# A change to a kernel

A Trainium2 kernel in raw Bass. Each change is traced through the code before it is run; then its result is given, and at the end why.

## The inputs

From the reference program:

~~~python
kernel_name = 'mk_gnn_preln_d4_gnn_r16_0a44e4'
~~~

The reference program's inputs, by name, type and shape:

~~~text
x: float32 [6250, 128]
src: int32 [200000]
dst: int32 [200000]
edge_type_8: int32 [200000]
edge_weight1: float32 [200000, 1]
L0_gnn_W: float32 [128, 256]
L0_gnn_b: float32 [128]
L1_gnn_W1: float32 [128, 128]
L1_gnn_b1: float32 [128]
L1_gnn_W2: float32 [128, 1]
L1_gnn_b2: float32 [1]
L1_gnn_W4: float32 [128, 128]
L1_gnn_b4: float32 [128]
L2_gnn_Wp: float32 [128, 128]
L2_gnn_bp: float32 [128]
L2_gnn_Wl: float32 [128, 128]
L2_gnn_bl: float32 [128]
L2_gnn_Wr: float32 [128, 128]
L3_gnn_weight: float32 [8, 128, 128]
L3_gnn_loop_weight: float32 [128, 128]
~~~

## The kernel

This version passes the check below. Parts that the changes do not touch are left out, as marked.

~~~python
import concourse.bass as bass
from concourse import mybir
from concourse.alu_op_type import AluOpType as ALU
from contextlib import ExitStack
import itertools
ACT = mybir.ActivationFunctionType
AXX = mybir.AxisListType.X
F32, I32, U32, BF16 = mybir.dt.float32, mybir.dt.int32, mybir.dt.uint32, mybir.dt.bfloat16
P = 128
TPG = 4
WIN = 64
CH = 4
NSLOT = 10
HP_SLOT = 7
HP_FIRST = 5
H3_SLOT = 5
NONE = 4
NONE_F = 3
PACK = 2
PACK_SHARE = 1168 / 1563
FIRST_SHARE = 880 / 1563
# ... lines 22 to 27 stand in the diff
MULTIPLY_STEP = 7
EARLY = 2
NQS = 3
NSR = 4
# ... lines 32 to 35 left out
        self.handle, self.value = handle, 0
    def up(self, by=1):
        self.value += by
        return self.value
def gnn_program(nc, ins, out):
    x_in = ins["x"]
    n_nodes, d = x_in.shape
    n_edges = ins["src"].shape[0]
    n_rel = ins["L3_gnn_weight"].shape[0]
    assert d == P
    nb = -(-n_nodes // P)
    npad = nb * P
    nt = -(-n_edges // P)
    ng = -(-nt // TPG)
    nr = -(-nt // P)
    npt = int(PACK_SHARE * nt + 1e-6) // TPG * TPG
    npg = npt // TPG
# ... lines 53 to 64 left out
    npg0 = npt0 // TPG
    bundle_of = {k: u for u, members in enumerate(bundles) for k in members}
    width_of = [bundle_w[bundle_of[k]] for k in range(npk)]
    place_of = [(k - bundles[bundle_of[k]][0]) * width_of[k] for k in range(npk)]
# ... lines 69 to 78 stand in the diff
    g_forms = [len(members) for members in g_bundles]
    chunks = [(c, min(CH, nb - c)) for c in range(0, nb, CH)]
    ready_at = [next((v for v, members in enumerate(g_bundles)
# ... lines 82 to 99 left out
    bundles3 = [list(range(k, min(len(packs3), k + per3))) for k in range(0, len(packs3), per3)]
    w3 = WIN3 * n_rel
# ... lines 102 to 104 left out
    with ExitStack() as ctx:
        def sb(name, shape, dt=F32):
            return ctx.enter_context(nc.sbuf_tensor(name, shape, dt))
        def sem(name):
            return Sem(ctx.enter_context(nc.semaphore(name)))
# ... lines 110 to 113 left out
        tab_pb = dram("tab_pb", (npad, P))
        tab_rel = dram("tab_rel", (npad * n_rel, P))
        dst_flat = dram("dst_flat", (nr * P * P,))
        parked = [dram("parked_rel", (P, nr * P), U32), dram("parked_wt", (P, nr * P))]
# ... lines 118 to 122 left out
        acc = sb("acc", [P, 2, npad])
# ... lines 124 to 126 left out
        spare = sb("rows", [P, HP_FIRST * hp_words])
        assert NSLOT * TPG * P <= HP_FIRST * hp_words
        rows = spare[:, 0:NSLOT * TPG * P].rearrange("p (a b c) -> p a b c", b=TPG, c=P)
        h3_words = TPG * H3 // 2
        rows_h3 = [spare[:, k * h3_words:(k + 1) * h3_words].bitcast(BF16).rearrange("p (t f) -> p t f", f=H3)
                   for k in range(H3_SLOT)]
# ... lines 133 to 139 stand in the diff
        win_node = sb("win_node", [P, ng])
        base_bint = sb("base_bint", [1, len(bundles) + len(g_bundles)], I32)
        col_node = sb("col_node", [P, len(bundles)])
        place = sb("place", [P, 2, P])
        third = sb("third", [P, nb * H3 // 2])
# ... lines 145 to 160 left out
        idx_rel = third[:, 0:rblk].bitcast(U32)
        wt = third[:, rblk:2 * rblk]
        wrel = third[:, 2 * rblk:2 * rblk + n_rel * P]
# ... lines 164 to 169 stand in the diff
        weights3 = acc[:, 1, :].rearrange("p (q c) -> p q c", c=SLOTS3 * n_rel)
        tmp_words = sb("tmp", [P, 4 * CH * P])
        tmp = tmp_words[:, :].rearrange("p (s b f) -> p s b f", s=4, f=P)
# ... lines 173 to 179 left out
        at = NSR * P // 2 + n_late
        iota_late = tmp_words[:, at:at + n_key // 2].bitcast(mybir.dt.int16)
        pairs_late = tmp_words[:, at + n_key // 2:at + 3 * (n_key // 2)].bitcast(BF16).rearrange("p (s k) -> p s k", s=2)
        idx_late = tmp_words[:, at + n_key // 2:at + n_key // 2 + n_late].bitcast(U32)
        assert at + 3 * (n_key // 2) <= 4 * CH * P
        turned_words = sb("turned_words", [P, max(2 * CH * P + nt3, NQS * n_key // 2)])
# ... lines 186 to 198 stand in the diff
        sum3 = wsum[:, 0:P]
        out3 = gsum[0:SLOTS3, 0:P]
        oneh = sb("oneh", [P, NONE_F, TPG, P])
# ... lines 202 to 217 left out
        ones = sb("ones", [P, P])
        iota_b = sb("iota_b", [P, P])
# ... lines 220 to 234 left out
        ps = [ctx.enter_context(nc.psum_tensor(f"ps{i}", [P, 512], F32)) for i in range(8)]
# ... lines 236 to 238 left out
        far3_banks = ps[5:8]
# ... lines 240 to 249 left out
        s_h = sem("s_h")
# ... lines 251 to 253 left out
        s_node = sem("s_node")
        s_relu = sem("s_relu")
        s_tab = [sem(f"s_tab{i}") for i in range(3)]
        s_tabh = sem("s_tabh")
        s_zero = sem("s_zero")
        s_row = [sem(f"s_row{i}") for i in range(max(NSLOT, HP_SLOT))]
        s_one = sem("s_one")
        s_onecol = sem("s_onecol")
        s_scat = sem("s_scat")
        s_add = sem("s_add")
# ... lines 264 to 283 left out
        s_key3 = sem("s_key3")
        s_key3T = sem("s_key3T")
# ... lines 286 to 291 left out
        s_sum3 = sem("s_sum3")
        s_rels3 = sem("s_rels3")
        s_out3 = sem("s_out3")
        s_place3 = sem("s_place3")
        s_put3 = sem("s_put3")
# ... lines 297 to 302 stand in the diff
        s_lo = sem("s_lo")
        s_park = sem("s_park")
        s_late = sem("s_late")
# ... lines 306 to 308 left out
        gen_sems = [{k: ctx.enter_context(nc.semaphore(f"g{layer}_{k}")) for k in
# ... lines 310 to 314 left out
        f_src, f_dst, f_rel = (scratch[:, i * rblk:(i + 1) * rblk] for i in range(4, 7))
# ... lines 316 to 319 left out
        tail = full_tiles - body
# ... lines 321 to 336 left out
        tiles = [min(TPG, nt - g * TPG) for g in range(ng)]
# ... lines 338 to 342 left out
        def rows_of(tab, c, m):
            return tab[c * P:(c + m) * P, :].rearrange("(b p) f -> p b f", p=P)
        plan = []
        bank_free, bank_held = {}, set()
        turn_at = {"bank": 0, "first": 0, "of": 6}
# ... lines 348 to 366 left out
        def node_up(count=1):
            return s_node.up(count)
        def x_up(c, count=1):
# ... lines 370 to 413 left out
        n_nmr = {}
# ... lines 415 to 421 left out
        def plan_pre(layer, i, c, m, early=False):
            if c not in n_nmr:
                yield from plan_stats(layer, i, c, m)
            h_at[c] = s_h.up()
            plan.append(("ln_h", dict(layer=layer, i=i, c=c, m=m, nmr=n_nmr[c], x=x_now.get(c, 0), tr=h_tr.get(c, 0),
# ... lines 427 to 433 stand in the diff
            plan_turn(c, m, slot)
            yield
            if layer == 1:
                k, free = take_bank()
# ... lines 438 to 441 left out
                plan.append(("p_out", dict(c=c, m=m, slot=slot, bank=k, mm=mm, stage=stage_free.get(slot, 0), relu=r,
                                           node=node_up())))
                give_bank(k, s_relu, r)
                stage_free[slot] = s_tab[slot].up(16 * 2)
            elif layer == 2:
                k, free = take_bank()
# ... lines 448 to 549 left out
        def plan_chunk(layer, i, c, m, added=0, gen=0, early=False):
# ... lines 551 to 553 left out
        def rounds(chains):
            chains, running = list(chains), []
            while chains or running:
                if chains:
                    running.append(chains.pop(0))
                running = [r for r in running if next(r, "end") != "end"]
                yield
# ... lines 561 to 563 left out
        def plan_edges_in():
# ... lines 565 to 567 left out
            for v in range(len(edge_maps)):
                for b0 in range(0, nr, CH):
                    k, free = take_bank()
# ... lines 571 to 583 left out
        win["total"] = s_prepT.up()
        win["all"] = s_prep.up()
# ... lines 586 to 599 stand in the diff
                    return
                sl = g % slots
                n_row[g] = s_row[sl].up(16 * tiles[g])
                plan.append(("gather", dict(layer=layer, g=g, slot=sl, free=slot_free.get(sl))))
# ... lines 604 to 607 left out
            n_group, n_gturn, n_gadd = {}, {}, {}
            tails, far_tails = [], {}
            def scatter(g):
                v = g_bundle_of[g]
                n_scat[g] = s_scat.up()
                slot_free[g % slots] = (s_scat, n_scat[g])
                first, last = g == g_bundles[v][0], g == g_bundles[v][-1]
                banks = 3 if layer == 3 else 2
                if first:
# ... lines 617 to 623 stand in the diff
            def finish_far(v, scat):
                st = dict(layer=layer, v=v, sums=sums, scat=scat, lo=s_glo.up(), free=n_gturn.get(v - 1, 0))
# ... lines 626 to 717 left out
            def plan_dense3():
# ... lines 719 to 721 left out
                def finish(u):
                    width = len(bundles3[u]) * w3
                    st = dict(u=u, width=width, slots=width // n_rel, cev=s_cev3.value, mult=s_mult3.up(), sum=s_sum3.up(),
                              rels=s_rels3.up(), out=s_out3.up(), place=s_place3.up(), put=s_put3.up(), sum_free=n_sum.get(u - 1, 0),
                              rels_free=n_rels.get(u - 1, 0), out_free=n_out.get(u - 1, 0), put_free=n_put.get(u - 1, 0),
                              put2=n_put.get(u - 2, 0), add_free=n_add.get(u - 1, 0))
                    n_mult[u], n_sum[u], n_rels[u], n_out[u], n_put[u] = (st[k] for k in ("mult", "sum", "rels", "out", "put"))
                    for q0 in range(0, nb, MULTIPLY_STEP):
                        plan.append(("mult3", dict(st, q0=q0, q1=min(nb, q0 + MULTIPLY_STEP))))
                        yield MULTIPLY_STEP * 400.0
                    for part in ("sum3", "rels3", "out3", "put3"):
                        plan.append((part, st))
                        yield 2000.0 if part == "rels3" else 0.0
                    plan.append(("add3", dict(u=u, put=n_put[u], add=s_add.value)))
                    n_add[u] = s_add.up()
                    yield 0.0
                for i in range(nt3 + NQ3 - 1):
# ... lines 739 to 745 stand in the diff
                        u, (t0, n) = k // per3, packs3[k]
                        n_cnt3[t] = s_count3.up()
                        plan.append(("count3", dict(i=t, pair=n_pair3[t], bank=2 * (k % 2), half=half, start=t == t0,
                                                    stop=t == t0 + n - 1, free=n_cev3.get(k - 2, 0) if t == t0 else 0)))
                        cost = 1700.0 + next(running, 0.0)
                        if t == t0 + n - 1:
                            n_cev3[k] = s_cev3.up()
                            plan.append(("evict3", dict(place=(k % per3) * w3, bank=2 * (k % 2), half=half, done=n_cnt3[t],
                                                        mult=n_mult.get(u - 1, 0) if k % per3 == 0 else 0)))
# ... lines 755 to 795 left out
            if layer == 0:
                for g in range(g0, min(g0 + 2, ng)):
# ... lines 798 to 803 stand in the diff
            if layer == 1:
                steps = ((1, expand), (4, scatter), (2, hidden), (2, gates), (0, gather), (0, fetch_window), (3, onehot),
# ... lines 806 to 818 left out
            by_pack = [(r, i, c, m) for (i, (c, m)), r in zip(enumerate(chunks), chunk_at) if layer == 2 and r is not None]
            running, first_bundle = [], g_bundle_of[g0]
# ... lines 821 to 827 stand in the diff
                for behind, step in steps:
                    if 0 <= turn - behind < ng - g0:
                        step(g0 + turn - behind)
                free = not dense3_left and next(self_steps, "end") == "end"
                for waiting, n_ready in ((by_group, first_bundle + len(n_gadd)), (by_pack, len(n_added))):
                    if free and waiting and len(running) < (0, 1, 2, 2)[layer] and n_ready >= waiting[0][0]:
                        _, i, c, m = waiting.pop(0)
# ... lines 835 to 871 left out
        def plan_general(layer, sums, g0):
            plan.append(("general", dict(layer=layer, sums=sums, g0=g0, add=s_add.value, gen=s_gen.up(),
                                         tab=[s.value for s in s_tab])))
        for layer in range(4):
            plan_edges(layer)
# ... lines 877 to 889 stand in the diff
                    chains += [plan_split(2, c, m, split_ready[c]) for c, m in chunks if c in taken]
                interleave(chains)
# ... lines 892 to 895 left out
        gen_one = rows[:, 3, :, :]
        gen_pd = rows[:, 5, :, :]
# ... lines 898 to 904 stand in the diff
            with e.Fori(lo, hi) as g:
                cols = bass.ds(g * TPG, TPG)
                rel, node = dst_rel[:, cols], win_node[:, bass.ds(g, 1)]
# ... lines 908 to 912 left out
                e.drain()
# ... lines 914 to 917 left out
                e.drain()
# ... lines 919 to 987 left out
        def sync_program(sp):
# ... lines 989 to 1008 left out
            for kind, st in plan:
# ... lines 1010 to 1032 left out
                                 ).then_inc(s_cld[u % 2].handle, 16)
                elif kind == "keys3":
# ... lines 1035 to 1040 stand in the diff
                    sp.dma_start(idx_rel, parked[0][:, :]).then_inc(s_late.handle, 16)
                    sp.dma_start(wt, parked[1][:, :]).then_inc(s_late.handle, 16)
                    sp.dma_start(wrel.rearrange("p (r o) -> p r o", r=n_rel),
                                 ins["L3_gnn_weight"].rearrange("r i o -> i r o")).then_inc(s_late.handle, 16)
                elif kind == "ln_h" and st["layer"] == 1:
# ... lines 1046 to 1051 stand in the diff
                    n = (H3, 0, 3 * P)[st["layer"]]
                    sp.dma_start(rows_of(tab_h3[st["layer"] // 2], c, m), h3[:, c:c + m, 0:n]).then_inc(s_tabh.handle, 16)
                elif kind == "p_out":
                    c, m, slot = st["c"], st["m"], st["slot"]
                    sp.wait_ge(s_relu.handle, st["relu"])
                    sp.dma_start(rows_of(tab_hp[:, 0:P], c, m), stage[:, slot, 0:m, :]).then_inc(s_tab[slot].handle, 16)
                    sp.wait_ge(s_node.handle, st["node"])
                    sp.dma_start(rows_of(tab_pb, c, m), stage2[:, slot, 0:m, :]).then_inc(s_tab[slot].handle, 16)
                elif kind == "rel":
                    b, sl = st["b"], st["sl"]
                    rel_rows = tab_rel.rearrange("(n r) f -> n (r f)", r=n_rel)
                    sp.wait_ge(s_relu.handle, st["relu"])
                    sp.wait_ge(s_node.handle, st["node"])
                    sp.dma_start(rel_rows[b * P:(b + 1) * P, :], stage_rel[:, sl, :]).then_inc(s_tab[sl].handle, 16)
                elif kind == "edges_begin" and st["layer"] == 2:
                    sp.wait_ge(s_tabh.handle, st["tabh"])
# ... lines 1068 to 1099 left out
        def gpsimd_program(pool):
# ... lines 1101 to 1112 left out
            for kind, st in plan:
                if kind == "windows":
                    pool.wait_ge(s_prep.handle, st["start"])
                elif kind == "edges_begin":
                    pool.wait_ge(s_tabh.handle, st["tabh"])
                    for k in range(3):
                        if st["tab"][k]:
                            pool.wait_ge(s_tab[k].handle, st["tab"][k])
                    if st["layer"] == 2:
                        pool.wait_ge(s_lo.handle, st["lo"])
                    elif st["layer"] == 3:
                        pool.wait_ge(s_late.handle, s_late.value)
                elif kind == "gather":
                    g = st["g"]
                    table, idx = tables[st["layer"]]
                    sl = st["slot"]
                    to = (rows_h3, rows_hp, rows_h3, rows_at)[st["layer"]][sl]
                    n = table.shape[1]
                    if st["free"]:
                        pool.wait_ge(st["free"][0].handle, st["free"][1])
                    for t in range(tiles[g]):
# ... lines 1134 to 1139 stand in the diff
                    pool.iota(iota_late, [[1, n_key]], base=0, channel_multiplier=0).then_inc(s_iota_late.handle, 1)
                elif kind == "late":
# ... lines 1142 to 1144 left out
                elif kind == "clear":
                    pool.wait_ge(s_prep.handle, st["all"])
                    pool.memset(acc[:, :, :], 0.0).then_inc(s_zero.handle, 1)
                elif kind == "post_mm" and st["layer"] == 0:
# ... lines 1149 to 1152 left out
                    pool.memset(acc[:, 0:2, c * P:(c + m) * P], 0.0).then_inc(s_zero.handle, 1)
                elif kind == "general":
                    flag = outside_flag(pool, st["layer"])
# ... lines 1156 to 1159 left out
        def scalar_program(act):
# ... lines 1161 to 1166 left out
            for kind, st in plan:
# ... lines 1168 to 1278 left out
                elif kind == "sum3":
                    act.wait_ge(s_mult3.handle, st["mult"])
                    if st["rels_free"]:
                        act.wait_ge(s_rels3.handle, st["rels_free"])
                    act.copy(sum3[:, 0:st["width"]], ps[4][:, 0:st["width"]]).then_inc(s_sum3.handle, 1)
                elif kind == "out3":
# ... lines 1285 to 1287 left out
                    act.copy(out3[0:st["slots"], :], ps[4][0:st["slots"], P:2 * P]).then_inc(s_out3.handle, 1)
                elif kind == "far_out":
                    n_part = P + 1 if st["sums"] == 2 else P
                    act.wait_ge(s_scat.handle, st["scat"])
                    if st["free"]:
# ... lines 1293 to 1298 stand in the diff
                    act.wait_ge(s_hid.handle, st["hid"])
                    if st["gate"]:
# ... lines 1301 to 1306 left out
                    if st["one"]:
                        act.wait_ge(s_one.handle, st["one"])
                    act.activation(gate[:, sl, 0:m], zed[:, sl, 0:m], ACT.Sigmoid, bias=b2[:, 0:1]
                                   ).then_inc(s_gate.handle, 1)
                elif kind == "general" and st["layer"] == 1:
                    flag = outside_flag(act, st["layer"])
                    with act.If(flag):
                        general_scalar(act, st["layer"])
        def vector_program(dve):
# ... lines 1316 to 1324 left out
            for kind, st in plan:
# ... lines 1326 to 1389 left out
                    dve.tensor_copy(stage_rel[:, sl, half:2 * half], node_banks[st["bank"][1]][:, 0:half]
                                    ).then_inc(s_node.handle, 1)
# ... lines 1392 to 1395 left out
                    dve.tensor_copy(to[:, c:c + m], node_banks[st["bank"]][:, 0:m]).then_inc(s_node.handle, 1)
# ... lines 1397 to 1460 left out
                elif kind == "onehot":
                    g = st["g"]
                    m = tiles[g]
                    if st["scat"]:
                        dve.wait_ge(s_scat.handle, st["scat"])
                    if st["layer"] == 1:
                        dve.wait_ge(s_gate.handle, st["gate"])
                    if st["layer"] in (1, 3):
                        for t in range(m):
                            col = g * TPG + t
# ... lines 1471 to 1473 left out
                        last.then_inc(s_one.handle, 1)
                    else:
                        cols = slice(g * TPG, g * TPG + m)
# ... lines 1477 to 1482 stand in the diff
                    i, slot = st["i"], st["i"] % NQ3
                    if st["count"]:
# ... lines 1485 to 1490 stand in the diff
                elif kind == "put3":
                    if st["put2"]:
                        dve.wait_ge(s_put3.handle, st["put2"])
                    n = st["slots"]
                    dve.tensor_scalar(place[0:n, st["u"] % 2, 0:WIN], iota_b[0:n, 0:WIN], col_node3[0:n, st["u"]:st["u"] + 1], None,
                                      ALU.is_equal).then_inc(s_place3.handle, 1)
                elif kind == "add3":
                    u = st["u"]
                    dve.wait_ge(s_put3.handle, st["put"])
                    dve.wait_ge(s_add.handle, st["add"])
                    start = dve.value_load(base3_int[0:1, u:u + 1], min_val=0, max_val=npad - WIN)
                    a = acc[:, 0, bass.ds(start, WIN)]
                    dve.tensor_tensor(out=a, in0=a, in1=ps[4][:, 2 * P:2 * P + WIN], op=ALU.add).then_inc(s_add.handle, 1)
# ... lines 1504 to 1577 left out
                    dve.tensor_tensor(out=v, in0=v, in1=rows_hp[st["slot"]][:, 0:m, 0:P], op=ALU.subtract
                                      ).then_inc(s_diff.handle, 1)
# ... lines 1580 to 1604 left out
        def vector_windows(dve, st):
# ... lines 1606 to 1692 left out
            dve.tensor_tensor(out=key[:, :], in0=key[:, :], in1=f_in, op=ALU.mult).then_inc(s_prep.handle, 1)
            dve.tensor_scalar(gi, gd, 0.0, None, ALU.is_ge).then_inc(s_prep.handle, 1)
            dve.wait_ge(s_prep.handle, n + 4)
            dve.tensor_scalar(key[:, :], key[:, :], 1.0, None, ALU.subtract).then_inc(s_prep.handle, 1)
# ... lines 1697 to 1703 left out
            dve.wait_ge(s_prepT.handle, st["total"])
            dve.tensor_scalar(outside[:, :], ps_t[0][0:1, 0:1], -1.0, float(n_edges + npt * P), ALU.mult, ALU.add
                              ).then_inc(s_prep.handle, 1)
            dve.wait_ge(s_prep.handle, st["all"])
# ... lines 1708 to 1713 stand in the diff
            first_row, first_col = rows3()
            n_packs = len(packs3)
            at = 8 * nt3
# ... lines 1717 to 1722 left out
            dve.drain()
# ... lines 1724 to 1729 left out
            dve.drain()
            for u, members in enumerate(bundles3):
                dve.tensor_scalar(base[:, u:u + 1], pack_abs[:, members[0]:members[0] + 1], float(npad - WIN), None, ALU.min)
            dve.drain()
            for u, members in enumerate(bundles3):
                a, b = members[0], members[-1] + 1
                nodes = first_col[:, u * SLOTS3:u * SLOTS3 + (b - a) * WIN3].rearrange("p (k w) -> p k w", w=WIN3)
                for w in range(WIN3):
# ... lines 1738 to 1743 stand in the diff
            k = t = 0
            for n, end in PACKS3:
# ... lines 1746 to 1749 left out
            dve.drain().then_inc(s_key3.handle, 1)
# ... lines 1751 to 1754 left out
            dve.drain()
# ... lines 1756 to 1758 left out
            dve.wait_ge(s_key3T.handle, st["spread"])
# ... lines 1760 to 1763 left out
            dve.drain()
            dve.tensor_scalar(f_in, f_key, 0.0, None, ALU.is_ge)
            dve.drain()
            dve.scalar_tensor_tensor(out=f_in, in0=f_key, scalar=float(WIN3), in1=f_in, op0=ALU.is_lt, op1=ALU.mult)
            dve.scalar_tensor_tensor(out=f_rel, in0=f_key, scalar=float(n_rel), in1=f_rel, op0=ALU.mult, op1=ALU.add)
            dve.drain()
            dve.scalar_tensor_tensor(out=f_rel, in0=f_blk, scalar=float(w3), in1=f_rel, op0=ALU.mult, op1=ALU.add)
            dve.tensor_reduce(out=n_inside3[:, :], in_=f_in, axis=AXX, op=ALU.add)
            dve.drain()
# ... lines 1773 to 1783 stand in the diff
            v = node_banks[st["bank"]][:, 0:m * P].rearrange("p (b f) -> p b f", f=P)
            dve.wait_ge(s_mm.handle, st["mm"])
            if layer == 0:
                dve.wait_ge(s_h.handle, st["read"])
                dve.tensor_tensor(out=xc, in0=v, in1=xc, op=ALU.add).then_inc(s_node.handle, 1)
                dve.wait_ge(s_node.handle, st["first"])
                dve.tensor_tensor(out=xc, in0=xc, in1=bcast(bias0, m), op=ALU.add).then_inc(s_node.handle, 1)
            elif layer == 1:
# ... lines 1792 to 1795 left out
                dve.wait_ge(s_node.handle, st["first"])
                dve.wait_ge(s_h.handle, st["read"])
# ... lines 1798 to 1845 left out
        def tensor_program(pe):
# ... lines 1847 to 1855 left out
            for kind, st in plan:
# ... lines 1857 to 1916 left out
                elif kind == "post_mm":
# ... lines 1918 to 1920 left out
                    if st["free"]:
                        pe.wait_ge(st["free"][0].handle, st["free"][1])
                    for j in range(m):
                        col = acc[:, 0, (c + j) * P:(c + j + 1) * P]
# ... lines 1925 to 1930 left out
                elif kind == "edges_begin":
                    pe.wait_ge(s_node.handle, st["node"])
# ... lines 1933 to 1935 left out
                        pe.wait_ge(s_lo.handle, st["lo"])
                elif kind == "keys3":
# ... lines 1938 to 1949 stand in the diff
                    pe.wait_ge(s_pair3.handle, st["pair"])
                    if st["free"]:
                        pe.wait_ge(s_cev3.handle, st["free"])
# ... lines 1953 to 1956 left out
                elif kind == "mult3":
                    q0, q1, width = st["q0"], st["q1"], st["width"]
                    if q0 == 0:
# ... lines 1960 to 1965 stand in the diff
                        last.then_inc(s_mult3.handle, 1)
                elif kind == "rels3":
# ... lines 1968 to 1970 left out
                    by_rel = sum3[:, 0:st["width"]].rearrange("p (c r) -> p c r", r=n_rel)
# ... lines 1972 to 1975 left out
                elif kind == "put3":
                    n = st["slots"]
                    pe.wait_ge(s_place3.handle, st["place"])
                    pe.wait_ge(s_out3.handle, st["out"])
                    if st["add_free"]:
# ... lines 1981 to 1986 stand in the diff
                    pe.wait_ge(s_row[slot].handle, st["row"])
                    if st["first"] and st["add"]:
                        pe.wait_ge(s_add.handle, st["add"])
# ... lines 1990 to 2001 left out
                    last.then_inc(s_scat.handle, 1)
# ... lines 2003 to 2065 left out
                        general_tensor(pe, st["layer"], st["sums"])
# ... lines 2067 to 2091 left out
~~~

## The check

Each version is built for the chip and then run in the instruction-level simulator with its race detector on. The run must end, and the outputs must be finite and agree with the reference within bounds. A version can fail by a data race, a semaphore race, a deadlock, NaN or inf, wrong values, a read of memory that it has not written, or a refusal by the build. The simulator fills memory that was never written with NaN and refuses most reads of bytes that still belong to an earlier tile.

## Change 1, to the kernel above

~~~diff
--- before.py
+++ after.py
@@ -22,6 +22,7 @@
 BUNDLE = 128
 PACKS3 = ((4, 36), (2, 76), (1, 148))
 WIN3, SLOTS3, NQ3 = 2, 16, 3
+HEAD_END, HEAD_WIN, HEAD_SPAN, HEAD_BATCH = 66, 16, 11, 4
 SPAN = 108
 MARGIN = 64
 H3 = 3 * 128 + 4
@@ -69,10 +70,18 @@
     wmax = max(bundle_w)
     nt3 = PACKS3[-1][1]
     ng3 = nt3 // TPG
+    heads = []
+    while not heads or heads[-1][-1] < HEAD_END - 1:
+        a = heads[-1][-1] + 1 if heads else ng3
+        n = max([m for m in range(1, HEAD_END - a + 1) if n_nodes * (2 * a + m) * m * TPG * TPG <= HEAD_SPAN * nt * nt] + [1])
+        heads.append(list(range(a, a + n)))
+    head_of = {g: e for e, members in enumerate(heads) for g in members}
+    head_batches = [list(range(e, min(len(heads), e + HEAD_BATCH))) for e in range(0, len(heads), HEAD_BATCH)]
+    nth = HEAD_END * TPG
     g_bundles = []
     while not g_bundles or g_bundles[-1][-1] < ng - 1:
         a = g_bundles[-1][-1] + 1 if g_bundles else 0
-        end = min(e for e in (ng3, npg0, npg, ng) if e > a)
+        end = min(e for e in (HEAD_END, npg0, npg, ng) if e > a)
         n = max(1, max([m for m in range(1, end - a + 1) if 2 * n_nodes * (a + m) * m * TPG * TPG <= SPAN * nt * nt] + [1]))
         g_bundles.append(list(range(a, a + n)))
     g_bundle_of = {g: v for v, members in enumerate(g_bundles) for g in members}
@@ -133,7 +142,6 @@
         rows_at = [rows[:, k, :, :] for k in range(NSLOT)]
         stage = spare[:, 0:2 * CH * P].rearrange("p (s b f) -> p s b f", s=2, f=P)
         stage2 = spare[:, 2 * CH * P:4 * CH * P].rearrange("p (s b f) -> p s b f", s=2, f=P)
-        stage_rel = spare[:, 0:3 * n_rel * P].rearrange("p (s f) -> p s f", s=3)
         rest2 = spare[:, 4 * CH * P:6 * CH * P].rearrange("p (s b f) -> p s b f", s=2, f=P)
         idx_src = sb("idx_src", [P, rblk], U32)
         dst_rel = sb("dst_rel", [P, rblk])
@@ -164,6 +172,8 @@
         at3 = 2 * rblk + n_rel * P
         iota3 = third[:, at3:at3 + nb * w3]
         pairs3 = third[:, at3 + nb * w3:at3 + (1 + NQ3) * nb * w3].rearrange("p (s k) -> p s k", s=NQ3)
+        stage_rel = third[:, at3 + nb * w3:at3 + nb * w3 + 3 * n_rel * P].rearrange("p (s f) -> p s f", s=3)
+        assert at3 + nb * w3 + 3 * n_rel * P <= nb * H3 // 2
         at3 += (1 + NQ3) * nb * w3
         srow3 = third[:, at3:at3 + NQ3 * P].rearrange("p (s r) -> p s r", s=NQ3)
         assert at3 + NQ3 * P <= nb * H3 // 2
@@ -186,13 +196,15 @@
         hT = turned_words[:, 0:2 * CH * P].rearrange("p (s e) -> p s e", s=2)
         hid = hT
         pairs = turned_words[:, 0:NQS * n_key // 2].bitcast(BF16).rearrange("p (s k) -> p s k", s=NQS)
-        key3 = sb("key3", [P, nt3])
+        base_head = sb("base_head", [1, len(heads)], I32)
+        sums_head = tmp_words[:, 0:2 * HEAD_BATCH * P].rearrange("p (s w) -> p s w", s=2)
         src_row3 = turned_words[:, 2 * CH * P:2 * CH * P + nt3]
         col_node3 = sb("col_node3", [SLOTS3, len(bundles3)])
         base3_int = sb("base3_int", [1, len(bundles3)], I32)
         n_inside3 = sb("n_inside3", [P, 1])
         outside3 = sb("outside3", [1, 1], I32)
         key = sb("key", [P, npt])
+        key3 = key[:, 0:nth]
         rest0 = key[:, 0:2 * CH * P].rearrange("p (s b f) -> p s b f", s=2, f=P)
         wsum = sb("wsum", [BUNDLE, P + 2])
         gsum = sb("gsum", [P, P + 2])
@@ -297,6 +309,9 @@
         s_glo = sem("s_glo")
         s_gev = sem("s_gev")
         s_gturn = sem("s_gturn")
+        s_hsum = sem("s_hsum")
+        s_hrel = sem("s_hrel")
+        s_idxh = sem("s_idxh")
         s_clean = sem("s_clean")
         s_part = sem("s_part")
         s_sub = sem("s_sub")
@@ -427,7 +442,7 @@
                                       read=h_read.get(c, 0), pack=h_pack["n"], store=list(h_kept), h=h_at[c])))
             x_read[c] = h_at[c]
             del n_nmr[c]
-            if layer == 1:
+            if layer in (1, 3):
                 s_tabh.up(16)
             yield
             slot = EARLY if early else next(turn_slots) % 2
@@ -586,14 +601,67 @@
         plan.append(("windows", win))
         slot_free = {slot: (s_park, s_park.value) for slot in range(H3_SLOT)}
         taken = set()
+        n_scat_head = {}
+        def plan_heads(rel):
+            slot_free.clear()
+            n_copy, n_put, tails = {}, {}, []
+            plan.append(("heads_begin", dict(tabh=s_tabh.value, node=s_node.value)))
+            def scatter(g, one, row):
+                e = head_of[g]
+                first, last = g == heads[e][0], g == heads[e][-1]
+                n_scat_head[g] = s_scat.up()
+                slot_free[g % NSLOT] = (s_scat, n_scat_head[g])
+                plan.append(("scatter_h", dict(g=g, slot=g % NSLOT, bank=e % 3, first=first, last=last, one=one, row=row,
+                                               copy=n_copy.get(e - 3, 0), put=n_put.get(e - 3, 0))))
+                if last:
+                    k, at = e // HEAD_BATCH, e % HEAD_BATCH
+                    n_copy[e] = s_hsum.up()
+                    plan.append(("sum_h", dict(bank=e % 3, half=k % 2, at=at, scat=n_scat_head[g],
+                                               rel=n_rel_h.get(k - 2, 0) if at == 0 else 0)))
+                    if e == head_batches[k][-1]:
+                        tails.append(finish(k))
+            n_rel_h = {}
+            def finish(k):
+                members = head_batches[k]
+                n_rel_h[k] = s_hrel.up()
+                bank = members[-1] % 3
+                plan.append(("rels_h", dict(half=k % 2, n=len(members), bank=bank, copy=n_copy[members[-1]])))
+                yield
+                for j, e in enumerate(members):
+                    plan.append(("add_h", dict(e=e, j=j, bank=bank, rel=n_rel_h[k], add=s_add.value)))
+                    s_add.up()
+                n_put[members[-1]] = s_add.value
+            n_row, n_one = {}, {}
+            for g in range(ng3, HEAD_END + 1):
+                if g < HEAD_END:
+                    n_row[g] = s_row[g % NSLOT].up(16 * tiles[g])
+                    plan.append(("gather_h", dict(g=g, slot=g % NSLOT, free=slot_free.get(g % NSLOT))))
+                    n_one[g] = s_one.up()
+                    plan.append(("onehot_h", dict(g=g, scat=n_scat_head.get(g - NONE_F, 0))))
+                next(rel, None)
+                if g % 3:
+                    next(rel, None)
+                for tail in [t for t in tails]:
+                    if next(tail, "end") == "end":
+                        tails.remove(tail)
+                if g > ng3:
+                    scatter(g - 1, n_one[g - 1], n_row[g - 1])
+            for tail in tails:
+                for _ in tail:
+                    pass
+            for _ in rel:
+                pass
         def plan_edges(layer):
             taken.clear()
             slots = (H3_SLOT, HP_SLOT, H3_SLOT, NSLOT)[layer]
-            if layer:
+            if layer in (1, 2):
                 slot_free.clear()
-            g0 = (npg0, 0, npg, ng3)[layer]
+            g0 = (npg0, 0, npg, HEAD_END)[layer]
             sums = 2 if layer < 2 else 1
             n_row, n_one, n_scat = {}, {}, {}
+            if layer == 3:
+                n_scat.update(n_scat_head)
+                added_before = s_add.value
             n_bc, n_pw, n_oneT, n_expand, n_hid, n_z, n_gate = ({} for _ in range(7))
             def gather(g):
                 if g in n_row:
@@ -617,7 +685,7 @@
                     for _ in far_tails.pop(v - banks, ()):
                         pass
                 plan.append(("scatter", dict(layer=layer, g=g, v=v, slot=g % slots, sums=sums, one=n_one[g], row=n_row[g],
-                                             first=first, last=last, add=n_gadd.get(v - banks, 0))))
+                                             first=first, last=last, add=n_gadd.get(v - banks, added_before if layer == 3 else 0))))
                 if last:
                     far_tails[v] = (finish3 if layer == 3 else finish_far)(v, n_scat[g])
                     tails.append(far_tails[v])
@@ -739,7 +807,8 @@
                     cost = 0.0
                     if i < nt3:
                         n_pair3[i] = s_pair3.up()
-                        plan.append(("pair3", dict(i=i, count=n_cnt3.get(i - NQ3, 0), pair=n_pair3[i])))
+                        plan.append(("pair3", dict(i=i, count=n_cnt3.get(i - NQ3, 0), pair=n_pair3[i],
+                                                   tab=[s.value for s in s_tab])))
                     t = i - NQ3 + 1
                     if t >= 0:
                         k = pack3_of[t]
@@ -798,6 +867,9 @@
                     gather(g)
                 plan.append(("clear", dict(all=win["all"])))
                 s_zero.up()
+            if layer == 3:
+                for g in range(g0, g0 + 3):
+                    gather(g)
             plan.append(("cleared", dict(zero=s_zero.value)))
             if layer:
                 plan_general(layer, sums, g0)
@@ -821,7 +893,7 @@
             self_steps = plan_late_self() if layer == 3 else iter(())
             per_turn, credit = pack_cost / (ng - g0) / (0.8 if layer == 3 else 0.9 if layer == 1 else 1.0), 0.0
             if layer == 2:
-                plan.append(("keys3", dict(rows=s_key3.up(), spread=s_key3T.up(), total=s_key3T.up())))
+                plan.append(("keys3", dict(rows=s_key3.up(), spread=s_key3T.up(), total=s_key3T.up(), heads=s_key3.up(4))))
             dense3_left = layer == 3
             for turn in range(turns):
                 tails[:] = [tail for tail in tails if next(tail, "end") != "end"]
@@ -877,13 +949,29 @@
             if layer == 2:
                 left = [(i, c, m) for i, (c, m) in enumerate(chunks) if c not in taken]
                 updates = rounds([plan_post(2, i, c, m, s_add.value, s_gen.value) for i, c, m in left])
-                def when_updated(i, c, m):
-                    while c not in n_nmr:
-                        next(updates)
-                    yield from plan_pre(3, i, c, m)
                 ahead = [(i, c, m) for i, (c, m) in enumerate(chunks) if c in taken]
-                for _ in rounds([when_updated(*chunk) for chunk in ahead + left]):
+                chains = [plan_pre(3, i, c, m) for i, c, m in ahead + left]
+                waiting, n_h = [c for _, c, _ in ahead + left], 0
+                def relations():
+                    for k in range(len(chains) + 1):
+                        if k < len(chains):
+                            next(chains[k])
+                            yield k
+                        if k:
+                            for _ in chains[k - 1]:
+                                yield k
+                            yield k
+                turn_at["first"], turn_at["of"] = 0, 3
+                rel, at = relations(), 0
+                while n_h < len(chains):
                     next(updates, None)
+                    if waiting[n_h] in n_nmr:
+                        next(chains[n_h])
+                        n_h += 1
+                    if at < n_h - 1:
+                        at = next(rel)
+                plan_heads(rel)
+                turn_at["first"], turn_at["of"] = 0, 6
             else:
                 chains = [plan_chunk(layer, i, c, m, s_add.value, s_gen.value) for i, (c, m) in enumerate(chunks) if c not in taken]
                 if layer == 1:
@@ -898,7 +986,7 @@
         gen_bank = ps[6]
         def outside_flag(eng, layer):
             flag = outside3 if layer == 3 else outside
-            return eng.value_load(flag[0:1, 0:1], min_val=0, max_val=n_edges + (npt + nt3) * P)
+            return eng.value_load(flag[0:1, 0:1], min_val=0, max_val=n_edges + (npt + nth) * P)
         def general_vector(e, layer, sums, lo, hi, in_packs):
             q = gen_sems[layer]
             idx = tables[layer][1]
@@ -1035,6 +1123,7 @@
                     sp.wait_ge(s_park.handle, s_park.value)
                     sp.wait_ge(s_count.handle, s_count.value)
                     sp.dma_start(tmp_words[:, 0:nt3].bitcast(U32), parked[0][:, 0:nt3]).then_inc(s_idx3.handle, 16)
+                    sp.dma_start(idx_head, parked[0][:, nt3:nth]).then_inc(s_idxh.handle, 16)
                 elif kind == "late":
                     sp.wait_ge(s_pack.handle, st["pack"])
                     sp.wait_ge(s_park.handle, s_park.value)
@@ -1046,6 +1135,10 @@
                     c, m = st["c"], st["m"]
                     sp.wait_ge(s_h.handle, st["h"])
                     sp.dma_start(rows_of(tab_hp[:, P:2 * P], c, m), h[:, c:c + m, :]).then_inc(s_tabh.handle, 16)
+                elif kind == "ln_h" and st["layer"] == 3:
+                    c, m = st["c"], st["m"]
+                    sp.wait_ge(s_h.handle, st["h"])
+                    sp.dma_start(rows_of(tab_pb, c, m), h[:, c:c + m, :]).then_inc(s_tabh.handle, 16)
                 elif kind == "split_lo":
                     c, m = st["c"], st["m"]
                     sp.wait_ge(s_lo.handle, st["lo"])
@@ -1134,6 +1227,17 @@
                         col = g * TPG + t
                         pool.indirect_dma_start(out=to[:, t, 0:n], out_offset=None, in_=table[:, :],
                                                 in_offset=bass.IndirectOffsetOnAxis(ap=idx[:, col:col + 1], axis=0)
+                                                ).then_inc(s_row[sl].handle, 16)
+                elif kind == "heads_begin":
+                    pool.wait_ge(s_tabh.handle, st["tabh"])
+                elif kind == "gather_h":
+                    g, sl = st["g"], st["slot"]
+                    if st["free"]:
+                        pool.wait_ge(st["free"][0].handle, st["free"][1])
+                    for t in range(tiles[g]):
+                        col = g * TPG + t
+                        pool.indirect_dma_start(out=rows_at[sl][:, t, :], out_offset=None, in_=tab_pb[:, :],
+                                                in_offset=bass.IndirectOffsetOnAxis(ap=idx_src[:, col:col + 1], axis=0)
                                                 ).then_inc(s_row[sl].handle, 16)
                 elif kind == "iota_late":
                     pool.wait_ge(s_node.handle, st["node"])
@@ -1293,6 +1397,14 @@
                         act.wait_ge(s_gturn.handle, st["free"])
                     at = 0 if st["layer"] == 1 else 2 * P
                     act.copy(gsum[:, 0:n_part], far_banks[st["v"] % 2][:, at:at + n_part]).then_inc(s_glo.handle, 1)
+                elif kind == "heads_begin":
+                    act.wait_ge(s_node.handle, st["node"])
+                elif kind == "sum_h":
+                    at = st["at"] * P
+                    act.wait_ge(s_scat.handle, st["scat"])
+                    if st["rel"]:
+                        act.wait_ge(s_hrel.handle, st["rel"])
+                    act.copy(sums_head[:, st["half"], at:at + P], far3_banks[st["bank"]][:, 0:P]).then_inc(s_hsum.handle, 1)
                 elif kind == "gates":
                     g = st["g"]
                     m, sl = tiles[g], g % 2
@@ -1477,6 +1589,25 @@
                         dve.tensor_tensor(out=onehb[:, g % NONE, 0:m, :], in0=iota_b[:, :].unsqueeze(1).to_broadcast([P, m, P]),
                                           in1=dst_rel[:, cols].unsqueeze(2).to_broadcast([P, m, P]), op=ALU.is_equal
                                           ).then_inc(s_one.handle, 1)
+                elif kind == "heads_begin":
+                    dve.wait_ge(s_late.handle, s_late.value)
+                elif kind == "onehot_h":
+                    g = st["g"]
+                    if st["scat"]:
+                        dve.wait_ge(s_scat.handle, st["scat"])
+                    for t in range(tiles[g]):
+                        col = g * TPG + t
+                        last = dve.tensor_scalar(oneh[:, g % NONE_F, t, :], iota_b[:, :], key3[:, col:col + 1], wt[:, col:col + 1],
+                                                 ALU.is_equal, ALU.mult)
+                    last.then_inc(s_one.handle, 1)
+                elif kind == "add_h":
+                    e, at = st["e"], P + st["j"] * HEAD_WIN
+                    dve.wait_ge(s_hrel.handle, st["rel"])
+                    dve.wait_ge(s_add.handle, st["add"])
+                    start = dve.value_load(base_head[0:1, e:e + 1], min_val=0, max_val=npad - HEAD_WIN)
+                    a = acc[:, 0, bass.ds(start, HEAD_WIN)]
+                    dve.tensor_tensor(out=a, in0=a, in1=far3_banks[st["bank"]][:, at:at + HEAD_WIN], op=ALU.add
+                                      ).then_inc(s_add.handle, 1)
                 elif kind == "keys3":
                     vector_keys3(dve, st)
                 elif kind == "pair3":
@@ -1485,6 +1616,8 @@
                         dve.wait_ge(s_count3.handle, st["count"])
                     if i == 0:
                         dve.wait_ge(s_iota3.handle, 1)
+                        for k in range(3):
+                            dve.wait_ge(s_tab[k].handle, st["tab"][k])
                     dve.tensor_scalar(srow3[:, slot, :], iota_b[:, :], src_row3[:, i:i + 1], None, ALU.is_equal)
                     dve.tensor_scalar(pairs3[:, slot, :], iota3, key3[:, i:i + 1], wt[:, i:i + 1], ALU.is_equal, ALU.mult
                                       ).then_inc(s_pair3.handle, 1)
@@ -1708,6 +1841,11 @@
         def rows3():
             at = 9 * nt3
             return tmp_words[0:1, at:at + nt3], tmp_words[0:1, at + nt3:at + nt3 + len(bundles3) * SLOTS3]
+        def heads_row():
+            at = 10 * nt3 + len(bundles3) * SLOTS3 + nth - nt3
+            return tmp_words[0:1, at:at + HEAD_END - ng3], tmp_words[0:1, at + HEAD_END - ng3:at + HEAD_END - ng3 + nth - nt3]
+        idx_head = tmp_words[:, 10 * nt3 + len(bundles3) * SLOTS3:10 * nt3 + len(bundles3) * SLOTS3 + nth - nt3].bitcast(U32)
+        assert 10 * nt3 + len(bundles3) * SLOTS3 + 2 * (nth - nt3) + HEAD_END - ng3 <= 4 * CH * P
         def vector_keys3(dve, st):
             idx, u_rel, u_blk, u_row = (tmp_words[:, k * nt3:(k + 1) * nt3].bitcast(U32) for k in range(4))
             f_rel, f_blk, f_key, f_in = (tmp_words[:, k * nt3:(k + 1) * nt3] for k in range(4, 8))
@@ -1738,6 +1876,21 @@
                     dve.tensor_scalar(nodes[:, :, w], pack_abs[:, a:b], base[:, u:u + 1], float(w), ALU.subtract, ALU.add)
                 dve.tensor_scalar(pack_far[:, a:b], pack_abs[:, a:b], base[:, u:u + 1], float(WIN - WIN3), ALU.subtract, ALU.is_gt)
             dve.tensor_copy(base3_int[:, :], base)
+            head_abs, head_row = heads_row()
+            head_base = tmp_words[0:1, 7 * nt3 + len(bundles3):7 * nt3 + len(bundles3) + len(heads)]
+            dve.tensor_tensor(out=head_abs, in0=dst_rel[0:1, nt3:nth].rearrange("p (g t) -> p g t", t=TPG)[:, :, 0],
+                              in1=win_node[0:1, ng3:HEAD_END], op=ALU.add)
+            dve.drain()
+            for e, members in enumerate(heads):
+                k = members[0] - ng3
+                dve.tensor_scalar(head_base[:, e:e + 1], head_abs[:, k:k + 1], float(npad - HEAD_WIN), None, ALU.min)
+            dve.drain()
+            dve.tensor_copy(base_head[:, :], head_base)
+            for e, members in enumerate(heads):
+                for g in members:
+                    k = g - ng3
+                    dve.tensor_scalar(head_row[:, k * TPG:(k + 1) * TPG], head_base[:, e:e + 1].to_broadcast([1, TPG]),
+                                      win_node[0:1, g:g + 1], None, ALU.subtract)
             dve.drain()
             dve.scalar_tensor_tensor(out=pack_off, in0=pack_far, scalar=4.0 * npad, in1=pack_off, op0=ALU.mult, op1=ALU.add)
             dve.drain()
@@ -1773,11 +1926,31 @@
             dve.scalar_tensor_tensor(out=f_rel, in0=f_rel, scalar=1.0, in1=f_in, op0=ALU.add, op1=ALU.mult)
             dve.tensor_tensor(out=n_inside3[:, :], in0=n_inside3[:, :], in1=n_inside[:, :], op=ALU.add)
             dve.drain()
-            dve.tensor_scalar(key3[:, :], f_rel, 1.0, None, ALU.subtract).then_inc(s_key3.handle, 1)
+            dve.tensor_scalar(key3[:, 0:nt3], f_rel, 1.0, None, ALU.subtract).then_inc(s_key3.handle, 1)
+            head_rel = idx_head.bitcast(F32)
+            head_key, head_in = (tmp_words[:, k * nt3:k * nt3 + nth - nt3] for k in (4, 6))
+            n_in_head = tmp_words[:, 5 * nt3:5 * nt3 + 1]
+            dve.wait_ge(s_idxh.handle, 16)
+            dve.tensor_scalar(idx_head, idx_head, n_rel - 1, None, ALU.bitwise_and)
+            dve.drain()
+            dve.tensor_copy(head_rel, idx_head)
+            dve.tensor_tensor(out=head_key, in0=dst_rel[:, nt3:nth], in1=ps[2][:, nt3:nth], op=ALU.subtract)
+            dve.drain()
+            dve.tensor_scalar(head_in, head_key, 0.0, None, ALU.is_ge)
+            dve.drain()
+            dve.scalar_tensor_tensor(out=head_in, in0=head_key, scalar=float(HEAD_WIN), in1=head_in, op0=ALU.is_lt, op1=ALU.mult)
+            dve.scalar_tensor_tensor(out=head_key, in0=head_key, scalar=float(n_rel), in1=head_rel, op0=ALU.mult, op1=ALU.add)
+            dve.drain()
+            dve.tensor_reduce(out=n_in_head, in_=head_in, axis=AXX, op=ALU.add)
+            dve.scalar_tensor_tensor(out=head_key, in0=head_key, scalar=1.0, in1=head_in, op0=ALU.add, op1=ALU.mult)
+            dve.drain()
+            dve.tensor_tensor(out=n_inside3[:, :], in0=n_inside3[:, :], in1=n_in_head, op=ALU.add)
+            dve.tensor_scalar(key3[:, nt3:nth], head_key, 1.0, None, ALU.subtract).then_inc(s_key3.handle, 1)
+            dve.drain().then_inc(s_key3.handle, 1)
             dve.wait_ge(s_key3T.handle, st["total"])
-            dve.tensor_scalar(outside3[:, :], ps[3][0:1, 64:65], -1.0, float(n_edges + (npt + nt3) * P), ALU.mult, ALU.add
+            dve.tensor_scalar(outside3[:, :], ps[3][0:1, 64:65], -1.0, float(n_edges + (npt + nth) * P), ALU.mult, ALU.add
                               ).then_inc(s_key3.handle, 1)
-            dve.wait_ge(s_key3.handle, st["rows"] + 2)
+            dve.wait_ge(s_key3.handle, st["rows"] + 4)
         def vector_self_add(dve, st):
             layer, i, c, m = st["layer"], st["i"], st["c"], st["m"]
             xc = x[:, c:c + m, :]
@@ -1938,12 +2111,13 @@
                     first_row, first_col = rows3()
                     pe.wait_ge(s_key3.handle, st["rows"])
                     pe.matmul(ps[2][:, 0:nt3], ones[0:1, :], first_row, start=True, stop=True)
+                    pe.matmul(ps[2][:, nt3:nth], ones[0:1, :], heads_row()[1], start=True, stop=True)
                     for u, members in enumerate(bundles3):
                         n = len(members) * WIN3
                         last = pe.matmul(ps[3][0:n, u:u + 1], first_col[:, u * SLOTS3:u * SLOTS3 + n], ones[0:1, 0:1],
                                          start=True, stop=True)
                     last.then_inc(s_key3T.handle, 1)
-                    pe.wait_ge(s_key3.handle, st["rows"] + 1)
+                    pe.wait_ge(s_key3.handle, st["rows"] + 3)
                     pe.matmul(ps[3][:, 64:65], ones[:, :], n_inside3[:, :], start=True, stop=True).then_inc(s_key3T.handle, 1)
                 elif kind == "count3":
                     slot = st["i"] % NQ3
@@ -1960,6 +2134,8 @@
                         pe.wait_ge(s_cev3.handle, st["cev"])
                         if st["sum_free"]:
                             pe.wait_ge(s_sum3.handle, st["sum_free"])
+                        if st["add_free"]:
+                            pe.wait_ge(s_add.handle, st["add_free"])
                     for q in range(q0, q1):
                         last = pe.matmul(ps[4][:, 0:width], h[:, q, :], weights3[:, q, 0:width], start=q == 0, stop=q == nb - 1)
                     if q1 == nb:
@@ -1981,6 +2157,26 @@
                         pe.wait_ge(s_add.handle, st["add_free"])
                     pe.matmul(ps[4][:, 2 * P:2 * P + WIN], out3[0:n, :], place[0:n, st["u"] % 2, 0:WIN], start=True, stop=True
                               ).then_inc(s_put3.handle, 1)
+                elif kind == "scatter_h":
+                    g, m, slot = st["g"], tiles[st["g"]], st["slot"]
+                    pe.wait_ge(s_one.handle, st["one"])
+                    pe.wait_ge(s_row[slot].handle, st["row"])
+                    if st["first"]:
+                        if st["copy"]:
+                            pe.wait_ge(s_hsum.handle, st["copy"])
+                        if st["put"]:
+                            pe.wait_ge(s_add.handle, st["put"])
+                    for t in range(m):
+                        last = pe.matmul(far3_banks[st["bank"]][:, 0:P], rows[:, slot, t, :], oneh[:, g % NONE_F, t, :],
+                                         start=st["first"] and t == 0, stop=st["last"] and t == m - 1)
+                    last.then_inc(s_scat.handle, 1)
+                elif kind == "rels_h":
+                    pe.wait_ge(s_hsum.handle, st["copy"])
+                    by_rel = sums_head[:, st["half"], 0:st["n"] * P].rearrange("p (c r) -> p c r", r=n_rel)
+                    for r in range(n_rel):
+                        last = pe.matmul(far3_banks[st["bank"]][:, P:P + st["n"] * HEAD_WIN], wrel[:, r * P:(r + 1) * P], by_rel[:, :, r],
+                                         start=r == 0, stop=r == n_rel - 1)
+                    last.then_inc(s_hrel.handle, 1)
                 elif kind == "scatter":
                     g, v, m, slot = st["g"], st["v"], tiles[st["g"]], st["slot"]
                     pe.wait_ge(s_one.handle, st["one"])
~~~

### Trace

1. Hunks in order.
 - Constants: `HEAD_END=66`, `HEAD_WIN=16`, `HEAD_BATCH=4`.
 - `heads`, `head_batches`, `nth=264`; a g_bundles boundary moves from 37 to 66.
 - `stage_rel` moves from `spare` to `third`.
 - `key3` becomes `key[:, 0:nth]`; `sums_head` lies in `tmp_words[:, 0:1024]`; `base_head` is new.
 - Semaphores `s_hsum`, `s_hrel`, `s_idxh` are new.
 - `s_tabh` also rises in layer 3, where h is stored in `tab_pb`.
 - `plan_heads` is new; layer 3 starts at group 66; its scatters get `added_before`.
 - `pair3` waits for `s_tab`; three gathers move up; `keys3` takes four more `s_key3` counts.
 - The layer-2 tail is rescheduled on banks 0-2.
 - Pool, ACT, DVE and PE get `_h` branches; `mult3` gains an `add_free` wait.

2. Sizes. `nt3=148`, so `ng3=37` and there are 29 head groups. `PACKS3` gives 9+20+72=101 packs. `parked[0] & (n_rel-1)` and `SLOTS3*n_rel` against a 128-column block give `n_rel=8`, so `w3=16` and, at eight packs per bundle, 13 bundles. `rows3` ends at 1480+208=1688, `idx_head` holds 1688..1804, `head_abs` 1804..1833, `head_row` 1833..1949. The limit is 2048, so the assert holds. Row width in PSUM is 264 of 512 columns of `ps[2]`.

3. Does the assert on `stage_rel` hold? It needs `at3 + nb*16 + 3072 <= 194*nb`. With `rblk=1664`, at3 is 3328+1024=4352, so nb must be at least 42. nb is not worked out from the node count here, so this stays a small risk. Removing the 592-byte `key3` offsets the small `base_head`.

4. `s_key3` by hand, base R=`rows`. The drain gives R, the 148-column key write R+1, the head key write R+2, the final drain R+3, `outside3` R+4. PE waits R+3 before reading `n_inside3`, whose last write precedes that drain. DVE ends on R+4. `up(4)` matches.

5. Does the key arithmetic have an unordered read on DVE? The Trainium skill's VectorE page warns that a same-engine read after write is not safe by itself. `head_abs`, drain, `head_base`, drain, then `head_row`; `bitwise_and`, drain, `tensor_copy`; key, drain, `head_in`, drain, the two fused ops, drain, reduce and mask, drain, final add. Each read after write among them has a drain between. `head_key` shares `f_rel`, but its write follows the read of `f_rel` with a drain between. `ps[2]` is read after `spread`, and PE is held at R+3.

6. Values: `dst_rel - (base - win_node)` is destination minus base. Times 8 plus relation stays below 128 when inside 16 nodes; outside becomes -1, which no iota column equals. The flag total grows by 116 tiles on both sides. `head_base` at 7*148+13 starts 13 words into that block; the placement of `base` is left out, so overlap is not decided there.

7. Is `key` free when `key3` overwrites it? DVE writes it in `keys3`, after `s_count` has held the SP load that DVE then needs. Later general use of the key columns is in omitted lines.

8. Gathers. Head slots start with no `free`. Pool waits `s_tabh`, which includes every layer-3 h store, each after `s_h`; those h values follow the layer-2 adds and hence the layer-2 scatters. Old rows are finished. First trip g=37: slot 7, row wait 64 more on `s_row[7]`. Middle g=47: slot 7 waits for scatter 37. Last g=65: slot 5. Group 66 then takes slot 6 with the scatter of 56, because `slot_free` is no longer cleared for layer 3.

9. One-hots: g=40 waits scatter 37, ring of 3. Group 66 gets scatter 63 by `n_scat.update(n_scat_head)`. DVE waited `s_late`, so `wt` is loaded.

10. PSUM ring. Does `rels_h` damage a later head? Batch 0 is heads 0..3, bank index 0 (`ps[5]`), columns 128..192. It waits for `s_hsum` of head 3, so its bit-clearing `start` meets a finished and copied sum. With single-group heads the scatter of 3 is at turn i, rels at i+1, adds at i+2, scatter of head 6 at i+3, and `put` is already known. ACT's read and DVE's reads therefore end before PE reuses the bank.

11. `sums_head` halves: batch 2 position 0 waits `s_hrel` of batch 0. The last tail is created inside the final `scatter`, after the tails pass, and is drained by the loop after it. The matmul takes `[128, 64]` moving columns per relation: legal and within one bank.

12. ACT writes `tmp` halves. Could normalisation still use them? ACT waits `s_scat`, downstream of `s_row`, `s_tabh` and all `s_h`, plus `s_node`. DVE has no later writes to `tmp`.

13. `stage_rel` overlaps `pairs3`. `pair3` at i=0 waits for all three `s_tab` totals before either write, covering the outgoing DMAs. Its first writers evict relation matmuls that need `wrel`; the SP load of `wrel` follows `s_pack`. PE's own wait on that load is omitted.

14. The scheduler. `at < n_h - 1` lets chain k turn only after its `ln_h`. For k=0 it yields 0, then k=1 needs n_h>=2, and the rest of chain 0 needs n_h>=3. Only two chains hold `hT`. Can three banks run out with `updates` also active? `take_bank` is omitted; the question stays open.

15. `add_h` adds into `acc[:, 0, ...]` before the `cleared` step. Is the layer-2 residue cleared and ordered? The clearing lines for layer 2 are left out, and DVE's `heads_begin` waits only for `s_late`. The deciding code is unseen.

16. Layer 3's first scatters wait `added_before`, so `ps[5:8]` is released. `mult3` waits for the preceding `add3` read of `ps[4]`, which is earlier in the plan, so no cycle arises. `tab_pb` readers of layer 1 are long finished.

17. No printed line yields a fault. The riskiest new access is `add_h` on `acc` and `ps[5:8]`: the bank side is closed by `pe.wait_ge(s_add.handle, st["put"])`, the clear side only in omitted code. The bank supply and the `third` assert are lesser risks. The forecast is a pass, with a data race as the main alternative.

Verdict before the run: it passes the check (chance of passing: 70 in 100).

### Result

The version passed the check. It also gave the right result on a Trainium2 chip.

## Why change 1 passed

A near version failed with a data race:

~~~text
PsumBankConflict: PSUM bank conflict (core 0): PE WRITE(ps4) and the earlier DVE READ(ps4) both use PSUM bank 4, partitions 0-31, and nothing orders them: the earlier instruction is DVE instruction #8817 and engine PE is only synchronized with DVE instructions through #8816.
Prior Instruction I-43687 : DVE TensorTensor out=[dt.float32@acc_set:R[DVE_tmp_43690][[12544, 128], [1, 64]]] in=[dt.float32@acc_set:R[DVE_tmp_43690][[12544, 128], [1, 64]], dt.float32@ps4_set+256:[[512, 128], [1, 64]]] op=AluOpType.add  update:S[s_add]++1
[cut]
~~~

From that version to this one:

~~~diff
--- before.py
+++ after.py
@@ -2135,4 +2135,6 @@
                         if st["sum_free"]:
                             pe.wait_ge(s_sum3.handle, st["sum_free"])
+                        if st["add_free"]:
+                            pe.wait_ge(s_add.handle, st["add_free"])
                     for q in range(q0, q1):
                         last = pe.matmul(ps[4][:, 0:width], h[:, q, :], weights3[:, q, 0:width], start=q == 0, stop=q == nb - 1)
~~~

The weakest place is PSUM bank 4 between two dense bundles. `add3` of bundle u-1 has DVE read `ps[4][:, 2 * P:2 * P + WIN]`, columns 256 to 319. `mult3` of bundle u then has PE write `ps[4][:, 0:width]`, at most columns 0 to 127. The columns are disjoint, but both lie in one bank. The Trainium skill's PSUM page states the rule: two engines must be kept apart by bank and quadrant, not by address, and nothing in the hardware arbitrates.

The other waits printed in `mult3` are on `s_cev3` and `s_sum3`. Neither names the DVE read. `put3` does wait for `add_free`, but it comes after `mult3` has written the bank. The added lines `if st["add_free"]:` and `pe.wait_ge(s_add.handle, st["add_free"])` stand ahead of the first matmul. The value is `n_add.get(u - 1, 0)`, the count raised by that read.

The near version lacks exactly these two lines. Its message pairs a DVE TensorTensor reading `ps4_set+256` with a PE write to ps4, with PE synchronized only through #8816 and the read being #8817. The writer's instruction is cut from the message; it is the `mult3` matmul by the repair, since the two lines ahead of that matmul are the only difference and the fault is gone with them.

The kernel before the change also lacked this wait. Some other wait on PE likely covered it.

The trace in hindsight. The forecast was right. Step 16 reached the deciding wait in half a sentence, and step 17 then named `add_h` as the riskiest access instead, so the bank 4 hazard was undervalued. Step 10 assumes single-group heads; taking nt as 1563, the first heads hold three groups, which only adds slack. Step 3's open size is settled by the message: the `acc` row of 12544 gives npad 6272 and nb 49, above the 42 needed. The `acc` clearing in step 15 and the bank supply in step 14 rested on left-out lines; the pass shows no fault there in the simulated run. Steps 6, 7 and 13 also stopped at left-out lines, and step 2 inferred `n_rel` instead of reading it.

To carry over. When a change reschedules work around a shared PSUM bank, check that the first matmul writing the bank waits for the last read by another engine, even at disjoint columns; a wait at a later matmul in the same bank comes too late.
